# A change to a kernel

A Trainium2 kernel in raw Bass for eight cores. Each change is traced through the code before it is run; then its result is given, and at the end why.

## The inputs

From the reference program:

~~~python
kernel_name = 'mk_recurrent_d1_jaxref_2048_cbf732'
def setup_inputs(seed: int = 0):
    np.random.seed(seed)
    _w = jnp.asarray
    def _L0_attn_setup():
        import jax, jax.numpy as jnp
        import numpy as np
        D_MODEL = 2048
        NHEAD = 16
        LN_EPS = 1e-05
        key = jax.random.key(seed)
        ks = jax.random.split(key, 6)
        scale = 1.0 / np.sqrt(D_MODEL)
        return {'x': jax.random.normal(ks[0], (4, 4096, D_MODEL), dtype=jnp.float32), 'Wq': jax.random.normal(ks[1], (D_MODEL, D_MODEL), dtype=jnp.float32) * scale, 'Wv': jax.random.normal(ks[2], (D_MODEL, D_MODEL), dtype=jnp.float32) * scale, 'Wg': jax.random.normal(ks[3], (D_MODEL, D_MODEL), dtype=jnp.float32) * scale, 'Wo': jax.random.normal(ks[4], (D_MODEL, D_MODEL), dtype=jnp.float32) * scale, 'beta': jnp.full((NHEAD,), -0.2, dtype=jnp.float32), 'ln_g': jnp.ones((D_MODEL,), dtype=jnp.float32), 'ln_b': jnp.zeros((D_MODEL,), dtype=jnp.float32)}
    _L0_attn_in = _L0_attn_setup()
    def _L0_ffn_setup():
        import jax, jax.numpy as jnp
        import numpy as np
        DIM = 2048
        INNER = 4 * DIM
        EPS = 1e-05
        def simple_rms_norm(x):
            d = x.shape[-1]
            n = jnp.linalg.norm(x, axis=-1, keepdims=True)
            return x / jnp.maximum(n, 1e-12) * jnp.sqrt(jnp.asarray(d, x.dtype))
        def activation_quant(x):
            scale = 127.0 / jnp.clip(jnp.max(jnp.abs(x), axis=-1, keepdims=True), EPS)
            return jnp.clip(jnp.round(x * scale), -128, 127) / scale
        def weight_quant(w):
            scale = 1.0 / jnp.clip(jnp.mean(jnp.abs(w)), EPS)
            return jnp.clip(jnp.round(w * scale), -1, 1) / scale
        def ste(x, q):
            return x + jax.lax.stop_gradient(q - x)
        def bitlinear158(x, w):
            xn = simple_rms_norm(x)
            xq = ste(xn, activation_quant(xn))
            wq = ste(w, weight_quant(w))
            return jnp.einsum('bsi,oi->bso', xq, wq)
        key = jax.random.key(seed)
        k1, k2, k3 = jax.random.split(key, 3)
        x = jax.random.normal(k1, (4, 2048, DIM), dtype=jnp.float32)
        w1 = jax.random.normal(k2, (INNER, DIM), dtype=jnp.float32) * DIM ** (-0.5)
        w2 = jax.random.normal(k3, (DIM, INNER), dtype=jnp.float32) * INNER ** (-0.5)
        return {'x': x, 'w1': w1, 'w2': w2}
    _L0_ffn_in = _L0_ffn_setup()
    _d = {
        "L0_attn_x": _L0_attn_in["x"],
        "L0_attn_Wq": _L0_attn_in["Wq"],
        "L0_attn_Wv": _L0_attn_in["Wv"],
        "L0_attn_Wg": _L0_attn_in["Wg"],
        "L0_attn_Wo": _L0_attn_in["Wo"],
        "L0_attn_beta": _L0_attn_in["beta"],
        "L0_attn_ln_g": _L0_attn_in["ln_g"],
        "L0_attn_ln_b": _L0_attn_in["ln_b"],
        "L0_ffn_w1": _L0_ffn_in["w1"],
        "L0_ffn_w2": _L0_ffn_in["w2"],
    }
    _x0 = _d["L0_attn_x"]
    _d["L0_attn_x"] = jax.random.normal(jax.random.fold_in(jax.random.key(seed), 1), (2, 16384, 2048), dtype=_x0.dtype)
    del _x0
    return _d
~~~

## The kernel

This version passes the check below. Parts that the changes do not touch are left out, as marked.

~~~python
import numpy as np
import ml_dtypes
import concourse.bass as bass
import concourse.mybir as mybir
from concourse.bass_utils import run_bass_kernel_spmd
from contextlib import ExitStack
F32 = mybir.dt.float32
BF16 = mybir.dt.bfloat16
FP16 = mybir.dt.float16
FP8 = mybir.dt.float8e4
AF = mybir.ActivationFunctionType
ALU = mybir.AluOpType
AX = mybir.AxisListType
D = 2048
INNER = 8192
NCORE = 8
TOK = 4096
# ... lines 18 to 25 left out
Q, GV, GG, GO = 0, 1, 2, 3
NRING = 5
NPF = 12
NW1 = 13
NW2 = 8
# ... lines 31 to 38 left out
        self.sem, self.n, self.table = sem, 0, table
    def up(self, *name, k=1):
        self.n += k
        if name:
            self.table[name] = self.n
        return k
    def mark(self, *name):
        self.table[name] = self.n
    def at(self, *name):
        return self.table.get(name, 1)
# ... lines 49 to 52 left out
def weight_tasks(hf, st, s):
    out = []
    if hf == 0:
        out += [("a", base_of(ABS1, st) + u) for u in share(ABS1.get(st, 0), s)]
# ... lines 57 to 61 left out
    return [(c, n) for n in range(4) for c in range(4)] + [(c, n) for c in range(4, 16) for n in range(4)]
def steps(hf, st):
# ... lines 64 to 69 stand in the diff
    tb, p = divmod(g, 4)
    return 8 * tb + p, 8 * tb + 4 + p
# ... lines 72 to 77 left out
def _program(nc, tables):
# ... lines 79 to 82 left out
    W_d = [dt(name, [16, 128, D], F32, "ExternalInput") for name in ("Wq", "Wv", "Wg", "Wo")]
# ... lines 84 to 90 left out
    out_d = dt("out", [TOK, D], F32, "ExternalOutput")
# ... lines 92 to 95 left out
    h_d = dt("h_tok", [TOK, INNER], BF16, "Internal")
    with ExitStack() as ctx:
        base = (nc.sbuf_base + 63) // 64 * 64
        spot = [0]
        def at(name, width, dtyp, off):
            return nc.alloc_sbuf_tensor_at(name, [128, width], dtyp, offset=base + off)
        OX, OY, ORING, OZ, OP, OBG, OWP, OSM = 0, 65536, 131072, 151552, 167936, 176128, 192512, 205824
# ... lines 103 to 108 stand in the diff
        junk = at("junk", 2048, BF16, OZ + 4096 * NPF)
        zb = at("zb", 2048, BF16, OZ + 4096 * NPF)
        St = [at(f"St{i}", 512, F32, OP + 2048 * i) for i in range(2)]
        sqt = [at(f"sqt{i}", 512, F32, OP + 4096 + 2048 * i) for i in range(2)]
        gate = [at(f"gate{i}", 512, BF16, OP + 1024 * i) for i in range(4)]
        nrmt = [at(f"nrmt{i}", 512, F32, OP + 4096 + 2048 * i) for i in range(2)]
        sst = [at(f"sst{i}", 512, BF16, OP + 1024 * i) for i in range(4)]
# ... lines 116 to 121 left out
        xqT = [[at(f"xqTa{i}", 2048, FP16, OY + 57344 + 4096 * i) for i in range(2)],
               [at(f"xqTb{i}", 2048, FP16, OWP + 4096 + 4096 * i) for i in range(2)]]
        bg = [at(f"bg{i}", 2048, F32, OBG + 8192 * i) for i in range(2)]
        qb = at("qb", 3072, FP16, OWP)
        wst = [at(f"wst{i}", 3584, FP8, OWP + 6144 + 3584 * i) for i in range(2)]
        T1 = [at(f"T1_{p}", 2048, FP16, 14336 * p) for p in range(4)]
        T2 = [at(f"T2_{p}", 2048, FP16, 14336 * p + 4096) for p in range(4)]
        S1 = [at(f"S1_{p}", 1024, FP16, 14336 * p + 8192) for p in range(4)]
        S2 = [at(f"S2_{p}", 1024, FP16, 14336 * p + 10240) for p in range(4)]
        S4 = [at(f"S4_{p}", 1024, FP16, 14336 * p + 12288) for p in range(4)]
        spots = ([57344, 61440] + [OZ + 4096 * i for i in range(4)] + [OY + 4096 * i for i in range(5)] + [OP, OP + 4096])
        wf = [at(f"wf{i}", 4096, FP8, spots[i]) for i in range(NW1)]
        u = [at(f"u{i}", 2048, F32, 86016 + 8192 * i) for i in range(4)]
        m1s = [at(f"m1s{i}", 512, F32, 118784 + 2048 * i) for i in range(2)]
        u3s = [at(f"u3s{i}", 512, F32, 122880 + 2048 * i) for i in range(2)]
        u2s = [at(f"u2s{i}", 512, F32, 126976 + 2048 * i) for i in range(4)]
# ... lines 138 to 146 left out
        hs = [at(f"hs{i}", 4096, BF16, 114688 + 8192 * i) for i in range(3)]
# ... lines 148 to 151 left out
        cb = [at(f"cb{i}", 512, F32, 180224 + 2048 * i) for i in range(8)]
        xres = [at(f"xres{i}", 512, F32, 196608 + 2048 * i) for i in range(3)]
# ... lines 154 to 190 left out
        BASE = [small(f"BASE{i}", 64, BF16) for i in range(2)]
# ... lines 192 to 195 left out
        ps = [ctx.enter_context(nc.psum_tensor(f"ps{i}", [128, 512], F32)) for i in range(8)]
        psb = [t.bitcast(BF16) for t in ps]
        psh = [t.bitcast(FP16) for t in ps]
        def tally(name):
            return Tally(ctx.enter_context(nc.semaphore(name)), tables.setdefault(name, {}))
        T = tally("t_done")
        V = tally("v_done")
        S = tally("s_done")
        G = tally("g_done")
        CL = tally("consts_loaded")
        XS = [[tally(f"x_loaded{k}_{i}") for i in range(len(xs[k]))] for k in range(2)]
        XQ = [[tally(f"xq_stored{k}_{i}") for i in range(2)] for k in range(2)]
# ... lines 208 to 214 stand in the diff
        WF = [tally(f"w1_loaded{i}") for i in range(NW1)]
        HD = [tally(f"h_stored{i}") for i in range(3)]
        HL = [tally(f"h_loaded{i}") for i in range(3)]
# ... lines 218 to 224 stand in the diff
        def y_at(c, n):
            return y[:, 2048 * c + 512 * n:2048 * c + 512 * n + 512]
# ... lines 227 to 236 left out
        tasks = {}
        order_bg = []
        for hf in range(2):
            for st in range(4):
                for s in range(64):
                    if (hf, st) == (0, Q) or (hf, st) == (0, GO):
                        continue
                    for t in weight_tasks(hf, st, s):
                        tasks.setdefault((hf, st, s), []).append((len(order_bg),) + t)
                        order_bg.append(t)
# ... lines 247 to 252 stand in the diff
            if g >= 2:
                if order_bg[g - 2][0] == "a":
# ... lines 255 to 257 left out
        def units_of(piece):
            return [(QS[j % 2], QS[j % 2].at("u", j)) for j in (8 * piece + 6, 8 * piece + 7)]
        def sync(b):
            for dst, src in ((idb, idb_i), (idh, idh_i), (iota, iota_i), (beta, beta_i), (lng, lng_i), (lnb, lnb_i)):
                b.dma_start(out=dst[:, :], in_=src).then_inc(CL.sem, CL.up("all", k=16))
            def load_x(i):
                k, before = i // 16, lag(xs, i)
                if before is not None:
                    b.wait_ge(V.sem, V.at("xqm", before))
                    b.wait_ge(S.sem, S.at("xnm", before))
                elif k == 1:
                    b.wait_ge(V.sem, V.at("yg", 0, 63))
# ... lines 270 to 274 left out
                b.dma_start(out=xq_d[i], in_=of(xqT, i)[:, :]).then_inc(t.sem, t.up("xq", i, k=16))
            def load_bg(g, unit):
# ... lines 277 to 282 stand in the diff
                for k, i in enumerate(pair_tiles(g)):
                    if tb > 0:
                        b.wait_ge(T.sem, T.at("pfree", g - 4))
                    elif k == 0:
                        b.wait_ge(T.sem, T.at("mm", 1, GG, 63))
# ... lines 288 to 297 left out
            for hf in range(2):
                for st in range(4):
# ... lines 300 to 310 left out
                    if hf == 0 and st == GO:
                        store_xq(30)
                        store_xq(31)
            def load_w1(w):
                ic, k = (w // 7) % 8, w % 7
                if w >= NW1:
                    b.wait_ge(T.sem, T.at("wfree", w - NW1))
                elif w >= 11:
                    for i in range(4):
                        b.wait_ge(SS[i].sem, SS[i].at("s", 1, 60 + i))
                elif w >= 6:
                    b.wait_ge(T.sem, T.at("mm", 1, GO, 63))
                if w < 56:
                    for t, v in units_of(ic):
                        b.wait_ge(t.sem, v)
                b.dma_start(out=wf[w % NW1][:, :], in_=wq1_d[ic, SLOT[ORDER[k]]]
                            ).then_inc(WF[w % NW1].sem, WF[w % NW1].up("w", w, k=16))
            nw = 0
            for chunk in range(32):
                tb, ic = divmod(chunk, 8)
# ... lines 331 to 336 left out
                if tb > 0 and ic == 0:
                    load_pair(4 * tb + 2)
# ... lines 339 to 345 stand in the diff
                    b.wait_ge(S.sem, S.at("sq", 63, 1, 1))
                    b.wait_ge(V.sem, V.at("hmx", 63, 1, 1))
                    b.wait_ge(T.sem, T.at(P3, 63, 1))
                    if v == 2:
                        b.wait_ge(V.sem, V.at("hn2"))
# ... lines 351 to 365 stand in the diff
                b.dma_start(out=pf[i % NPF][:, :], in_=xp_d[128 * i:128 * i + 128, :]
                            ).then_inc(PF[i % NPF].sem, PF[i % NPF].up("p", i, k=16))
            def store_unit(j):
                b.wait_ge(V.sem, V.at("unit", j))
                if j < 64:
                    ic, kt = divmod(j, 8)
# ... lines 372 to 391 left out
            nxt = 16 + NRING - 1
            for hf in range(2):
                for st in range(4):
                    if hf == 0 and st == Q:
                        continue
                    for s in range(64):
                        r_now = ring(hf, st, s // 4)
                        if st == GV and s >= 4:
                            c, n = divmod(s, 4)
# ... lines 401 to 403 left out
                            b.tensor_tensor(tok(sumq, n), tok(sumq, n), sqt[s % 2][:, :], ALU.add
# ... lines 405 to 414 stand in the diff
                        if hf == 1 and s > 0:
                            store_units(hf, st, s - 1)
                        if st == GO:
                            o, t = divmod(s, 16)
                            i = 16 * hf + t
                            b.wait_ge(S.sem, S.at("ev", hf, GO, s))
# ... lines 421 to 427 left out
            def store_h(d, pr):
# ... lines 429 to 431 left out
                for k, t in enumerate(pair_tiles(4 * tb + p)):
                    dst = h_d[128 * t:128 * t + 128, :].rearrange("p (a f) -> p a f", a=2)[:, :, 512 * ic:512 * ic + 512]
                    b.dma_start(out=dst, in_=h[i][:, 1024 * k:1024 * k + 1024].rearrange("p (a f) -> p a f", a=2)
                                ).then_inc(HD[i].sem, HD[i].up("h", d, pr, k=16))
# ... lines 436 to 445 left out
            def ask(f):
# ... lines 447 to 453 stand in the diff
                for k in range(4):
                    b.wait_ge(SS[k].sem, SS[k].n)
                b.dma_start(out=xres[i][:, :], in_=x_d[128 * t:128 * t + 128, c0:c0 + 512]
                            ).then_inc(XR[i].sem, XR[i].up("x", f, k=16))
                b.dma_start(out=sin[i][:, :], in_=s_d[128 * t:128 * t + 128, c0:c0 + 512]
                            ).then_inc(SI[i].sem, SI[i].up("s", f, k=16))
            for f in range(3):
# ... lines 461 to 472 stand in the diff
            which, pr = divmod(q, 2)
            tiles = pair_tiles(2 * blk + pr)
            second, right = ((0, 0), (1, 1), (1, 0), (0, 1))[which]
            return tiles[second], 1024 * right + 512 * op
        def make_sums(b, own):
            def sums(g):
# ... lines 479 to 483 left out
                b.tensor_tensor(S1[p][:, :], T2[p][:, 0:1024], T2[p][:, 1024:2048], ALU.add).then_inc(V.sem, V.up("S1", g))
# ... lines 485 to 490 left out
        def vector(b):
# ... lines 492 to 502 left out
            def x_first(i):
# ... lines 504 to 512 left out
                b.tensor_scalar(fx[:, 0:1], mv[:, 1:2], LN_EPS, None, ALU.add).then_inc(V.sem, V.up())
# ... lines 514 to 522 left out
            def x_second(i):
# ... lines 524 to 529 left out
                b.scalar_tensor_tensor(fx[:, 8:9], fx[:, 6:7], 0.5, fx[:, 7:8], ALU.mult, ALU.add).then_inc(V.sem, V.up())
# ... lines 531 to 547 left out
                before = lag(xqm, i)
                if before is not None:
                    b.wait_ge(T.sem, T.at("xqt", before, 1))
# ... lines 551 to 553 left out
            def x_third(i):
                t = of(xqT, i)
                before = lag(xqT, i)
                if before is not None:
                    b.wait_ge(of(XQ, i).sem, of(XQ, i).at("xq", before))
# ... lines 559 to 562 left out
            def pref_stats(g):
# ... lines 564 to 571 left out
                for jj in range(2):
# ... lines 573 to 578 left out
                    b.bn_aggr(pmv[:, 2 * jj:2 * jj + 2], pbst[:, :]).then_inc(V.sem, V.up())
# ... lines 580 to 606 left out
            for k in range(4):
                own()
                b.reduce_sum(zsum[0:16, k:k + 1], ps[4 + k][0:16, :], AX.X).then_inc(V.sem, V.up())
# ... lines 610 to 619 left out
            b.tensor_copy(zT[:, :], ps[7][:, 0:256]).then_inc(V.sem, V.up("zT"))
            def unit(g, j):
# ... lines 622 to 643 left out
                b.tensor_scalar(w[:, 0:2048], qb[:, 512:2560], -1.0, None, ALU.add, saturate=False).then_inc(V.sem, V.up())
# ... lines 645 to 649 left out
            def weight_mean(k):
                b.wait_ge(S.sem, S.at("abs", 64 * k + 63))
# ... lines 652 to 659 left out
            for hf in range(2):
# ... lines 661 to 666 left out
                for s, (c, n) in enumerate(steps(hf, GV)):
                    if hf == 0 and n == 0:
                        b.wait_ge(T.sem, T.at("carry", c))
                        own()
                        b.tensor_copy(carry[:, c:c + 1], ps[4][:, c:c + 1]).then_inc(V.sem, V.up("carry", c))
                    b.wait_ge(T.sem, T.at("mm", hf, GV, s))
# ... lines 673 to 677 left out
                    b.tensor_tensor_scan(St[s % 2][:, :], lam[:, c:c + 1].broadcast_to([128, 512]), ps[s % 4][:, :],
                                         carry[:, c:c + 1] if n == 0 else St[(s - 1) % 2][:, 511:512],
                                         ALU.mult, ALU.add).then_inc(V.sem, V.up("scan", hf, s))
# ... lines 681 to 693 left out
                b.tensor_tensor(tok(sumy, 3), tok(sumy, 3), y_at(15, 3), ALU.add).then_inc(V.sem, V.up("sumy", hf, 63))
# ... lines 695 to 710 left out
                def gated(s):
# ... lines 712 to 714 left out
                    b.scalar_tensor_tensor(y_at(c1, n1), nrmt[s % 2][:, :], lnb[:, c1:c1 + 1], gate[s % 4][:, :],
                                           ALU.add, ALU.mult).then_inc(V.sem, V.up("yg", hf, s))
# ... lines 717 to 741 left out
            def add_max(d, pr):
                tb, ic, p = d // 16, (d // 2) % 8, 2 * (d % 2) + pr
                i = (2 * d + pr) % 3
                for k, t in enumerate(pair_tiles(4 * tb + p)):
                    b.wait_ge(S.sem, S.at("h", d, pr, k))
                    b.reduce_max(col(HM, 8 * t + ic), h[i][:, 1024 * k:1024 * k + 1024], AX.X, apply_absolute_value=True
                                 ).then_inc(V.sem, V.up("hmx", d, pr, k))
# ... lines 749 to 757 left out
            for d in range(64):
                for pr in range(2):
                    b.wait_ge(T.sem, T.at(P6, d, pr))
                    b.tensor_copy(u2s[2 * (d % 2) + pr][:, :], ps[2 * (d % 2) + pr][:, :]).then_inc(V.sem, V.up("u2s", d, pr))
                if d > 0:
                    add_max(d - 1, 0)
                for pr in range(2):
                    b.wait_ge(T.sem, T.at(P7, d, pr))
                    b.tensor_copy(u3s[pr][:, :], ps[2 * (d % 2) + pr][:, :]).then_inc(V.sem, V.up("u3s", d, pr))
# ... lines 767 to 790 left out
            b.wait_ge(S.sem, S.at("sq", 63, 1, 1))
# ... lines 792 to 799 left out
            b.scalar_tensor_tensor(fh[:, 64:96], fh[:, 64:96], 0.5, E2[:, :], ALU.mult, ALU.add).then_inc(V.sem, V.up())
# ... lines 801 to 814 left out
            def quantise(blk, q):
                g = 8 * blk + q
                k, pr, half = q // 4, (q // 2) % 2, q % 2
                t = pair_tiles(2 * blk + pr)[k]
                b.wait_ge(HL[g % 3].sem, HL[g % 3].at("h", g))
                b.tensor_scalar(hq[g % 3][:, :], hs[g % 3][:, :], col(AH, t), OFF, ALU.mult, ALU.add
                                ).then_inc(V.sem, V.up("hq", g))
            def turned(blk, k, jj):
                pr, kt = jj // 8, 8 * (jj % 8)
                tc = 32 * blk + 16 * k + jj
                b.wait_ge(T.sem, T.at("ht", tc))
# ... lines 826 to 828 left out
            def sum12(blk, pr):
                own()
                b.tensor_tensor(V1[pr][:, :], R2[pr][:, 0:4096], R2[pr][:, 4096:8192], ALU.add).then_inc(V.sem, V.up("s1", blk, pr))
# ... lines 832 to 839 left out
            def finish(f):
                q, i = f % 8, f % 3
                b.wait_ge(S.sem, S.at("silu", f))
                b.wait_ge(SI[i].sem, SI[i].at("s", f))
# ... lines 844 to 850 stand in the diff
            for q in range(8):
                k = q // 4
                for jj in range(4 * (q % 4), 4 * (q % 4) + 4):
                    turned(0, k, jj)
                if q + 3 < 8:
                    quantise(0, q + 3)
            for seg in range(16):
                blk, op = divmod(seg, 2)
                if op == 0:
                    if blk > 0:
                        for jj in range(8, 16):
# ... lines 862 to 880 stand in the diff
                            turned(blk + 1, 0, jj)
                        quantise(blk + 1, 3 + q)
# ... lines 883 to 888 stand in the diff
                finish(8 * seg + 1)
                if op == 1 and blk < 7:
                    for q in range(2):
                        for jj in range(4 * q, 4 * q + 4):
                            turned(blk + 1, 1, jj)
                        if q == 0:
                            quantise(blk + 1, 7)
# ... lines 896 to 901 stand in the diff
                finish(120 + q)
        def scalar(b):
# ... lines 904 to 912 left out
            def x_scale(i):
# ... lines 914 to 920 left out
                before = lag(xnm, i)
                if before is not None:
                    b.wait_ge(T.sem, T.at("xnt", before, 1))
# ... lines 924 to 945 left out
            def pref_base(g):
# ... lines 947 to 954 left out
                for jj in range(4):
                    b.activation(BASE[p][:, 16 * jj:16 * jj + 16], expc[p][:, 16 * jj:16 * jj + 16], AF.Exp,
                                 bias=pbias[p][:, jj:jj + 1]).then_inc(S.sem, S.up("base", g))
# ... lines 958 to 961 left out
            def evac(hf, st, s, c, n, bank):
                b.wait_ge(T.sem, T.at("mm", hf, st, s))
                if st == Q:
                    if hf == 1 and s == 0:
                        b.wait_ge(T.sem, T.at("mm", 0, GO, 63))
# ... lines 967 to 971 left out
                    b.activation(y_at(c, n), ps[bank][:, :], AF.Copy).then_inc(S.sem, S.up("ev", hf, st, s))
                elif st == GG:
                    if s >= 4:
                        b.wait_ge(V.sem, V.at("yg", hf, s - 4))
                    elif s == 0:
                        b.wait_ge(V.sem, V.at("yvar", hf, 3))
                    b.activation(gate[s % 4][:, :], ps[bank][:, :], AF.Silu).then_inc(S.sem, S.up("ev", hf, st, s))
                else:
                    if s >= 4:
                        b.wait_ge(SS[s % 4].sem, SS[s % 4].at("s", hf, s - 4))
                    elif s == 0:
                        b.wait_ge(V.sem, V.at("yg", hf, 63))
                    b.activation(sst[s % 4][:, :], ps[bank][:, :], AF.Copy).then_inc(S.sem, S.up("ev", hf, st, s))
            def weights(key):
                for g, kind, j in tasks.get(key, ()):
                    b.wait_ge(bg_loaded(g).sem, bg_loaded(g).at("bg", g))
                    if kind == "a":
                        b.activation(bg[g % 2][:, :], bg[g % 2][:, :], AF.Abs, accum_out=absw[:, j:j + 1]
                                     ).then_inc(S.sem, S.up("abs", j))
# ... lines 991 to 1048 left out
            def m1(d, pr):
# ... lines 1050 to 1052 left out
                b.activation(m1s[pr][:, :], ps[2 * (d % 2) + pr][:, :], AF.Copy).then_inc(S.sem, S.up("m1s", d, pr))
# ... lines 1054 to 1056 left out
            def second(d, pr):
# ... lines 1058 to 1060 left out
                if n >= 3:
                    b.wait_ge(HD[i].sem, HD[i].at("h", (n - 3) // 2, (n - 3) % 2))
                    b.wait_ge(V.sem, V.at("hmx", (n - 3) // 2, (n - 3) % 2, 1))
# ... lines 1064 to 1067 left out
                for k, t in enumerate(pair_tiles(4 * tb + p)):
                    own()
                    b.activation(hsq[:, :], h[i][:, 1024 * k:1024 * k + 1024], AF.Square, accum_out=col(HS, 8 * t + ic)
                                 ).then_inc(S.sem, S.up("sq", d, pr, k))
            m1(0, 0)
            m1(0, 1)
            for d in range(64):
# ... lines 1075 to 1086 left out
                for pr in range(2):
                    v = u[2 * (d % 2) + pr]
                    b.wait_ge(T.sem, T.at(P4, d, pr))
                    b.activation(v[:, 1024:1536], ps[2 * (d % 2) + pr][:, :], AF.Gelu, scale=e1_of(d, pr, 1)
# ... lines 1091 to 1094 left out
                    b.activation(v[:, 0:1024], v[:, 0:1024], AF.Gelu, scale=e1_of(d, pr, 0)).then_inc(S.sem, S.up("g", d, pr))
            second(63, 0)
# ... lines 1097 to 1129 stand in the diff
                    b.wait_ge(T.sem, T.at(P1, "d", seg, pr))
# ... lines 1131 to 1153 stand in the diff
                    b.activation(n1s[pr][:, :], ps[pr][:, :], AF.Copy).then_inc(S.sem, S.up("n3s", seg, pr))
                for pr in range(2):
                    b.wait_ge(V.sem, V.at("c22", "d", seg, pr))
                    silu(8 * seg + 2 + pr, cb[2 + pr])
# ... lines 1158 to 1165 stand in the diff
        def tensor(b):
            b.wait_ge(CL.sem, CL.at("all"))
            b.wait_ge(V.sem, V.at("init"))
            def turn_n(i):
                b.wait_ge(S.sem, S.at("xnm", i))
                for hb in range(2):
# ... lines 1172 to 1175 left out
                    for k in range(8):
                        c = 8 * hb + k
                        mm = b.transpose(psb[2 + hb][:, 128 * k:128 * k + 128], of(xnm, i)[:, 128 * c:128 * c + 128], idb[:, :])
                    mm.then_inc(T.sem, T.up("xnt", i, hb))
            def turn_q(i):
                b.wait_ge(V.sem, V.at("xqm", i))
                for hb in range(2):
                    b.wait_ge(S.sem, S.at("xne", i, hb))
                    for k in range(8):
                        c = 8 * hb + k
                        mm = b.transpose(psh[2 + hb][:, 128 * k:128 * k + 128], of(xqm, i)[:, 128 * c:128 * c + 128], idh[:, :])
                    mm.then_inc(T.sem, T.up("xqt", i, hb))
            def pref_group(g):
                b.wait_ge(S.sem, S.at("base", g))
                for jj in range(4):
                    i = 4 * g + jj
                    for k in range(4):
                        mm = b.matmul(ps[4 + k][0:16, :], BASE[g % 2][:, 16 * jj:16 * jj + 16],
                                      pf[i % NPF][:, 512 * k:512 * k + 512], start=(i == 0), stop=(i == NPT - 1))
                    mm.then_inc(T.sem, T.up("pt", i))
# ... lines 1196 to 1204 stand in the diff
                    T.mark("blk", r)
            order = q0_steps()
# ... lines 1207 to 1230 left out
            for dc in range(16):
                mm = b.matmul(ps[7][:, 16 * dc:16 * dc + 16], zb[0:16, 128 * dc:128 * dc + 128], idb[0:16, 0:16],
                              start=True, stop=True)
            mm.then_inc(T.sem, T.up("ztr"))
            b.wait_ge(V.sem, V.at("zT"))
            for hf in range(2):
                if hf == 1:
                    for s, (c, n) in enumerate(steps(1, Q)):
# ... lines 1239 to 1244 left out
                        else:
                            b.wait_ge(S.sem, S.at("ev", 0, GO, 63))
# ... lines 1247 to 1249 left out
                for s, (c, n) in enumerate(steps(hf, GV)):
                    r = ring(hf, GV, c)
                    if s >= 4:
                        b.wait_ge(V.sem, V.at("scan", hf, s - 4))
                    else:
# ... lines 1255 to 1265 stand in the diff
                for s, (c, n) in enumerate(steps(hf, GG)):
                    if s >= 4:
# ... lines 1268 to 1281 left out
                for s in range(0, 64, 2):
                    o, t0 = divmod(s, 16)
                    bank = OB[s // 2 % 3]
                    if s >= 6:
                        b.wait_ge(S.sem, S.at("ev", hf, GO, s - 5))
                    else:
                        b.wait_ge(S.sem, S.at("ev", hf, GG, 63))
                        b.wait_ge(V.sem, V.at("yvar", hf, 3))
                    if o == 0:
# ... lines 1291 to 1303 stand in the diff
                                mm.then_inc(T.sem, T.up())
# ... lines 1305 to 1309 left out
            b.matmul(ps[2][:, 0:1], ones[:, :], wcol[:, 1:2], start=True, stop=True).then_inc(T.sem, T.up("wtot", 1))
# ... lines 1311 to 1313 left out
            def burst(k, d):
# ... lines 1315 to 1318 left out
                for pr in range(2):
# ... lines 1320 to 1322 left out
                    if k == P1:
                        bank = x
                        if d >= 2:
                            b.wait_ge(S.sem, S.at("c21", d - 2, pr))
                        else:
                            b.wait_ge(S.sem, S.at("ev", 1, GO, 63))
                            b.wait_ge(V.sem, V.at("wmean", 1))
                        b.wait_ge(TL[2 * p].sem, TL[2 * p].at("t", g))
                    elif k == P2:
                        bank = 6 + pr
                        if d > 0:
                            b.wait_ge(V.sem, V.at("c11", d - 1, pr))
                    elif k == P6:
                        bank = x
                        b.wait_ge(S.sem, S.at("m1s", d, pr))
                        b.wait_ge(V.sem, V.at("S2", g))
                    elif k == P5:
                        bank = 4 + pr
# ... lines 1341 to 1343 left out
                    elif k == P7:
                        bank = x
                        b.wait_ge(V.sem, V.at("u2s", d, pr))
                        b.wait_ge(V.sem, V.at("S3", g))
                    elif k == P4:
                        bank = x
                        b.wait_ge(V.sem, V.at("u3s", d, pr))
                    else:
                        bank = 4 + pr
                        b.wait_ge(V.sem, V.at("c22", d, pr))
                        b.wait_ge(V.sem, V.at("S4", g))
                    for kt in range(8):
                        mm = b.matmul(ps[bank][:, :], operand(k, p, kt), wf[w % NW1][:, 512 * kt:512 * kt + 512],
                                      start=(k in (P1, P2, P5) and kt == 0), stop=(k in (P2, P4, P3) and kt == 7),
                                      skip_group_check=True)
                    mm.then_inc(T.sem, T.up(k, d, pr))
# ... lines 1360 to 1374 left out
            def turn_h(blk, k, jj):
# ... lines 1376 to 1381 left out
                for i in range(8):
                    k0 = 128 * (8 * (jj % 4) + i)
                    mm = b.transpose(psh[6 + tc % 2][:, 128 * i:128 * i + 128], hq[g % 3][:, k0:k0 + 128], idh[:, :])
                mm.then_inc(T.sem, T.up("ht", tc))
# ... lines 1386 to 1390 left out
            for seg in range(16):
                blk, op = divmod(seg, 2)
                for k in ORDER:
                    for kp in range(4):
                        v = 28 * seg + 4 * ORDER.index(k) + kp
                        b.wait_ge(WG[v % NW2].sem, WG[v % NW2].at("w", v))
                        for pr in range(2):
                            bank = {P1: 0, P6: 0, P7: 0, P4: 0, P2: 2, P5: 4, P3: 4}[k] + pr
# ... lines 1399 to 1421 left out
                            for j in range(8):
                                mm = b.matmul(ps[bank][:, :], operand2(k, pr, 8 * kp + j), wg[v % NW2][:, 512 * j:512 * j + 512],
                                              start=(k in (P1, P2, P5) and kp == 0 and j == 0),
                                              stop=(k in (P2, P4, P3) and kp == 3 and j == 7), skip_group_check=True)
                            if pr == 1:
                                mm.then_inc(T.sem, T.up("vfree", v))
                            elif kp == 3:
                                mm.then_inc(T.sem, T.up())
                            if kp == 3:
                                T.mark(k, "d", seg, pr)
                            slot = 2 * kp + pr
# ... lines 1433 to 1484 left out
        in_maps.append(dict(shared, xr=xc, xpref=pref))
# ... lines 1486 to 1495 left out
~~~

## The check

Each version is built for the chip and then run in the instruction-level simulator with its race detector on. The run must end, and the outputs must be finite and agree with the reference within bounds. A version can fail by a data race, a semaphore race, a deadlock, NaN or inf, wrong values, a read of memory that it has not written, or a refusal by the build. The simulator fills memory that was never written with NaN and refuses most reads of bytes that still belong to an earlier tile.

## Change 1, to the kernel above

~~~diff
--- before.py
+++ after.py
@@ -64,6 +64,21 @@
     if hf == 0 and st == Q:
         return q0_steps()
     return [(c, n) for c in range(16) for n in range(4)]
+def weight_slots():
+    slot, before, held, nxt = [], [], {}, 0
+    for r in range(128):
+        hf, st, q = r // 64, r // 16 % 4, r % 16
+        if st == GO and 5 <= q < 9:
+            k = NRING + 4 * hf + q - 5
+        elif st == GO and q >= 14:
+            k = slot[r - 9]
+        else:
+            k = nxt % NRING
+            nxt += 1
+        slot.append(k)
+        before.append(held.get(k))
+        held[k] = r
+    return slot, before
 def ring(hf, st, piece):
     return 64 * hf + 16 * st + piece
 def pair_tiles(g):
@@ -103,6 +118,9 @@
         xn = at("xn", 32768, BF16, OX)
         y = at("y", 32768, BF16, OY)
         wr = [at(f"wr{i}", 2048, BF16, ORING + 4096 * i) for i in range(NRING)]
+        wr += [at(f"wra{i}", 2048, BF16, OBG + 4096 * i) for i in range(4)]
+        wr += [at(f"wrb{i}", 2048, BF16, OZ + 4096 * i) for i in range(4)]
+        wslot, wprev = weight_slots()
         sumy = at("sumy", 2048, F32, OZ)
         sumq = at("sumq", 2048, F32, OZ + 8192)
         pf = [at(f"pf{i}", 2048, BF16, OZ + 4096 * i) for i in range(NPF)]
@@ -208,7 +226,7 @@
         PF = [tally(f"pref_loaded{i}") for i in range(NPF)]
         BG = [tally(f"bg_loaded{i}") for i in range(2)]
         BF = [tally(f"bg_loaded_f{i}") for i in range(2)]
-        RG = [tally(f"ring_loaded{i}") for i in range(NRING)]
+        RG = [tally(f"ring_loaded{i}") for i in range(NRING + 8)]
         QS = [tally(f"quant_stored{i}") for i in range(2)]
         SS = [tally(f"s_stored{i}") for i in range(4)]
         TL = [tally(f"pair_loaded{i}") for i in range(8)]
@@ -218,7 +236,7 @@
         WG = [tally(f"w2_loaded{i}") for i in range(NW2)]
         XR = [tally(f"res_loaded{i}") for i in range(3)]
         SI = [tally(f"s_loaded{i}") for i in range(3)]
-        OS = [tally(f"out_stored{i}") for i in range(3)]
+        OS = [tally(f"out_stored{i}") for i in range(8)]
         OB = ((0, 1), (4, 5), (6, 7))
         def xn_at(c, n):
             return xn[:, 2048 * c + 512 * n:2048 * c + 512 * n + 512]
@@ -247,6 +265,7 @@
         for d in range(64):
             tasks[("f1", d)] = [(len(order_bg), "q", 64 + d)]
             order_bg.append(("q", 64 + d))
+        g_half1 = min(t[0][0] for k, t in tasks.items() if k[0] == 1)
         def bg_loaded(g):
             return (BG if g < tasks[("f1", 0)][0][0] else BF)[g % 2]
         def bg_free(b, g):
@@ -277,6 +296,8 @@
                 bg_free(b, g)
                 if g < 2:
                     b.wait_ge(T.sem, T.at("pz", NPT // 4 - 1))
+                elif g in (g_half1, g_half1 + 1):
+                    b.wait_ge(T.sem, T.at("mm", 0, GO, 63))
                 b.dma_start(out=bg[g % 2][:, :], in_=w12_d[unit]).then_inc(bg_loaded(g).sem, bg_loaded(g).up("bg", g, k=16))
             def load_pair(g):
                 tb, p = divmod(g, 4)
@@ -339,7 +360,39 @@
                     load_pair(4 * tb + 3)
             for j in (126, 127):
                 b.wait_ge(QS[j % 2].sem, QS[j % 2].at("u", j))
+            def load_h(g):
+                blk, q = divmod(g, 8)
+                k, pr, half = q // 4, (q // 2) % 2, q % 2
+                t = pair_tiles(2 * blk + pr)[k]
+                if g >= 3:
+                    b.wait_ge(T.sem, T.at("ht", 4 * (g - 3) + 3))
+                else:
+                    b.wait_ge(V.sem, V.at("hmx", 63, 1, 1))
+                    b.wait_ge(S.sem, S.at("sq", 63, 1, 1))
+                if g == 2:
+                    b.wait_ge(HD[0].sem, HD[0].at("h", 63, 0))
+                if q == 0:
+                    d = min(63, 16 * ((2 * blk + 1) // 4) + 15)
+                    for dd in (d - 1, d):
+                        for pp in range(2):
+                            i = (2 * dd + pp) % 3
+                            b.wait_ge(HD[i].sem, HD[i].at("h", dd, pp))
+                b.dma_start(out=hs[g % 3][:, :], in_=h_d[128 * t:128 * t + 128, 4096 * half:4096 * half + 4096]
+                            ).then_inc(HL[g % 3].sem, HL[g % 3].up("h", g, k=16))
+            def piece_of(tc):
+                blk, jj = divmod(tc, 32)
+                if jj >= 24:
+                    return 56 * blk + (jj - 24) // 2
+                return 56 * (blk - 1) + 28 + (8 + jj // 2 if jj < 16 else 24 + (jj - 16) // 2)
+            for g in range(3):
+                load_h(g)
+            follow = {}
+            for g in range(11, 64):
+                follow.setdefault(piece_of(4 * (g - 3) + 3) + NW2, []).append(g)
             for v in range(8 * 56):
+                if v == NW2:
+                    for g in range(3, 11):
+                        load_h(g)
                 if v >= NW2:
                     b.wait_ge(T.sem, T.at("vfree", v - NW2))
                 else:
@@ -351,15 +404,21 @@
                 op, k, kp = (v // 28) % 2, (v // 4) % 7, v % 4
                 b.dma_start(out=wg[v % NW2][:, :], in_=wq2_d[op, SLOT[ORDER[k]], kp]
                             ).then_inc(WG[v % NW2].sem, WG[v % NW2].up("w", v, k=16))
-            for i in range(3):
-                b.wait_ge(OS[i].sem, OS[i].at("o", 125 + (i + 1) % 3))
+                for g in follow.get(v, ()):
+                    load_h(g)
+            for q in range(8):
+                b.wait_ge(OS[q].sem, OS[q].at("o", 120 + q))
         def pool(b):
             def load_w(r):
                 hf, st, piece = r // 64, r // 16 % 4, r % 16
-                if r >= NRING:
-                    b.wait_ge(T.sem, T.at("blk", r - NRING))
-                b.dma_start(out=wr[r % NRING][:, :], in_=W_d[st][piece]
-                            ).then_inc(RG[r % NRING].sem, RG[r % NRING].up("w", r, k=16))
+                if wprev[r] is not None:
+                    b.wait_ge(T.sem, T.at("blk", wprev[r]))
+                elif r >= NRING and hf == 0:
+                    b.wait_ge(S.sem, S.at("abs", 63))
+                elif r >= NRING:
+                    b.wait_ge(V.sem, V.at("yg", 1, 63))
+                b.dma_start(out=wr[wslot[r]][:, :], in_=W_d[st][piece]
+                            ).then_inc(RG[wslot[r]].sem, RG[wslot[r]].up("w", r, k=16))
             def load_pref(i):
                 if i >= NPF:
                     b.wait_ge(T.sem, T.at("pt", i - NPF))
@@ -405,10 +464,8 @@
                                             ).then_inc(G.sem, G.up("sumq", hf, s))
                         if st != GO:
                             limit = r_now + NRING if s % 4 == 0 else 0
-                        elif s % 16 == 15:
-                            limit = ring(hf, GO, 4 * (s // 16) + 3) + NRING + 1
                         else:
-                            limit = r_now + NRING if s == 0 else 0
+                            limit = ring(hf, GO, {0: 9, 15: 13, 31: 16, 47: 19}.get(s, 0))
                         while nxt < min(128, limit):
                             load_w(nxt)
                             nxt += 1
@@ -447,7 +504,7 @@
                 t, c0 = fin_place(f)
                 i = f % 3
                 if f >= 3:
-                    b.wait_ge(OS[i].sem, OS[i].n)
+                    b.wait_ge(V.sem, V.at("out", f - 3))
                 else:
                     for j in (126, 127):
                         b.wait_ge(QS[j % 2].sem, QS[j % 2].at("u", j))
@@ -461,12 +518,12 @@
                 ask(f)
             for f in range(128):
                 t, c0 = fin_place(f)
-                i = f % 3
+                q = f % 8
                 b.wait_ge(V.sem, V.at("out", f))
-                b.dma_start(out=out_d[128 * t:128 * t + 128, c0:c0 + 512], in_=xres[i][:, :]
-                            ).then_inc(OS[i].sem, OS[i].up("o", f, k=16))
                 if f + 3 < 128:
                     ask(f + 3)
+                b.dma_start(out=out_d[128 * t:128 * t + 128, c0:c0 + 512], in_=cb[q][:, :]
+                            ).then_inc(OS[q].sem, OS[q].up("o", f, k=16))
         def fin_place(f):
             seg, q = divmod(f, 8)
             blk, op = divmod(seg, 2)
@@ -844,7 +901,10 @@
                 b.tensor_tensor(cb[q][:, :], cb[q][:, :], sin[i][:, :], ALU.mult).then_inc(V.sem, V.up("fm", f))
                 b.wait_ge(XR[i].sem, XR[i].at("x", f))
                 b.wait_ge(V.sem, V.at("fm", f))
-                b.tensor_tensor(xres[i][:, :], xres[i][:, :], cb[q][:, :], ALU.add).then_inc(V.sem, V.up("out", f))
+                b.tensor_tensor(cb[q][:, :], cb[q][:, :], xres[i][:, :], ALU.add).then_inc(V.sem, V.up("out", f))
+            def cb_free(q, seg):
+                if seg > 0:
+                    b.wait_ge(OS[q].sem, OS[q].at("o", 8 * (seg - 1) + q))
             own()
             for q in range(3):
                 quantise(0, q)
@@ -862,19 +922,20 @@
                             turned(blk, 1, jj)
                     sum12(blk, 0)
                     sum12(blk, 1)
-                elif blk < 7:
+                if seg > 0:
+                    for q in range(2, 8):
+                        finish(8 * (seg - 1) + q)
+                if op == 1 and blk < 7:
                     for q in range(3):
                         quantise(blk + 1, q)
                 for pr in range(2):
                     b.wait_ge(T.sem, T.at(P2, "d", seg, pr))
                     b.wait_ge(S.sem, S.at("n1s", seg, pr))
+                    cb_free(pr, seg)
                     b.tensor_tensor(cb[pr][:, :], ps[2 + pr][:, :], n1s[pr][:, :], ALU.add).then_inc(V.sem, V.up("c11", "d", seg, pr))
                 if op == 0:
                     sum34(blk, 0)
                     sum34(blk, 1)
-                if seg > 0:
-                    for q in range(2, 8):
-                        finish(8 * (seg - 1) + q)
                 if op == 1 and blk < 7:
                     for q in range(4):
                         for jj in range(4 * q, 4 * q + 4):
@@ -883,6 +944,7 @@
                 for pr in range(2):
                     b.wait_ge(T.sem, T.at(P5, "d", seg, pr))
                     b.wait_ge(S.sem, S.at("n3s", seg, pr))
+                    cb_free(2 + pr, seg)
                     b.tensor_tensor(cb[2 + pr][:, :], ps[4 + pr][:, :], n1s[pr][:, :], ALU.add
                                     ).then_inc(V.sem, V.up("c22", "d", seg, pr))
                 finish(8 * seg)
@@ -896,6 +958,7 @@
                 for pr in range(2):
                     b.wait_ge(T.sem, T.at(P3, "d", seg, pr))
                     b.wait_ge(S.sem, S.at("n2s", seg, pr))
+                    cb_free(6 + pr, seg)
                     b.tensor_tensor(cb[6 + pr][:, :], ps[4 + pr][:, :], n2s[pr][:, :], ALU.add
                                     ).then_inc(V.sem, V.up("c12", "d", seg, pr))
             for q in range(2, 8):
@@ -1097,33 +1160,12 @@
             second(63, 1)
             b.wait_ge(V.sem, V.at("hn2"))
             b.activation(fh[:, 64:96], fh[:, 32:64], AF.Sqrt).then_inc(S.sem, S.up("hnrm"))
-            def load_h(blk, q):
-                g = 8 * blk + q
-                k, pr, half = q // 4, (q // 2) % 2, q % 2
-                t = pair_tiles(2 * blk + pr)[k]
-                if g >= 3:
-                    b.wait_ge(T.sem, T.at("ht", 4 * (g - 3) + 3))
-                else:
-                    b.wait_ge(V.sem, V.at("hmx", 63, 1, 1))
-                    b.wait_ge(S.sem, S.at("sq", 63, 1, 1))
-                if g == 2:
-                    b.wait_ge(HD[0].sem, HD[0].at("h", 63, 0))
-                if q == 0:
-                    d = min(63, 16 * ((2 * blk + 1) // 4) + 15)
-                    for dd in (d - 1, d):
-                        for pp in range(2):
-                            i = (2 * dd + pp) % 3
-                            b.wait_ge(HD[i].sem, HD[i].at("h", dd, pp))
-                b.dma_start(out=hs[g % 3][:, :], in_=h_d[128 * t:128 * t + 128, 4096 * half:4096 * half + 4096]
-                            ).then_inc(HL[g % 3].sem, HL[g % 3].up("h", g, k=16))
             def silu(f, src):
                 q = f % 8
                 t, c0 = fin_place(f)
                 if src is not cb[q] and f >= 8:
-                    b.wait_ge(V.sem, V.at("out", f - 8))
+                    b.wait_ge(OS[q].sem, OS[q].at("o", f - 8))
                 b.activation(cb[q][:, :], src[:, :], AF.Silu, scale=col(E2, t)).then_inc(S.sem, S.up("silu", f))
-            for q in range(8):
-                load_h(0, q)
             for seg in range(16):
                 blk, op = divmod(seg, 2)
                 for pr in range(2):
@@ -1131,23 +1173,14 @@
                     if seg > 0:
                         b.wait_ge(V.sem, V.at("c22", "d", seg - 1, pr))
                     b.activation(n1s[pr][:, :], ps[pr][:, :], AF.Copy).then_inc(S.sem, S.up("n1s", seg, pr))
-                if op == 0 and blk < 7:
-                    for q in range(3):
-                        load_h(blk + 1, q)
                 for pr in range(2):
                     b.wait_ge(V.sem, V.at("c11", "d", seg, pr))
                     silu(8 * seg + pr, cb[pr])
-                if op == 1 and blk < 7:
-                    load_h(blk + 1, 3)
-                    load_h(blk + 1, 4)
                 for pr in range(2):
                     b.wait_ge(T.sem, T.at(P6, "d", seg, pr))
                     if seg > 0:
                         b.wait_ge(V.sem, V.at("c12", "d", seg - 1, pr))
                     b.activation(n2s[pr][:, :], ps[pr][:, :], AF.Copy).then_inc(S.sem, S.up("n2s", seg, pr))
-                if op == 1 and blk < 7:
-                    load_h(blk + 1, 5)
-                    load_h(blk + 1, 6)
                 for pr in range(2):
                     b.wait_ge(T.sem, T.at(P7, "d", seg, pr))
                     b.wait_ge(V.sem, V.at("c11", "d", seg, pr))
@@ -1158,8 +1191,6 @@
                 for pr in range(2):
                     b.wait_ge(T.sem, T.at(P4, "d", seg, pr))
                     silu(8 * seg + 4 + pr, ps[pr])
-                if op == 1 and blk < 7:
-                    load_h(blk + 1, 7)
                 for pr in range(2):
                     b.wait_ge(V.sem, V.at("c12", "d", seg, pr))
                     silu(8 * seg + 6 + pr, cb[6 + pr])
@@ -1196,9 +1227,9 @@
                 T.mark("pz", g)
             def project(hf, st, s, c, n, bank):
                 r = ring(hf, st, c)
-                b.wait_ge(RG[r % NRING].sem, RG[r % NRING].at("w", r))
+                b.wait_ge(RG[wslot[r]].sem, RG[wslot[r]].at("w", r))
                 for dc in range(16):
-                    mm = b.matmul(ps[bank][:, :], wr[r % NRING][:, 128 * dc:128 * dc + 128], xn_at(dc, n),
+                    mm = b.matmul(ps[bank][:, :], wr[wslot[r]][:, 128 * dc:128 * dc + 128], xn_at(dc, n),
                                   start=(dc == 0), stop=(dc == 15))
                 mm.then_inc(T.sem, T.up("mm", hf, st, s))
                 if n == 3:
@@ -1255,11 +1286,11 @@
                         b.wait_ge(S.sem, S.at("ev", hf, Q, 63))
                         b.wait_ge(V.sem, V.at("xqe", 16 * hf + 15, 1))
                     if hf == 0 and n == 0:
-                        b.wait_ge(RG[r % NRING].sem, RG[r % NRING].at("w", r))
+                        b.wait_ge(RG[wslot[r]].sem, RG[wslot[r]].at("w", r))
                         if c > 0:
                             b.wait_ge(V.sem, V.at("carry", c - 1))
                         for dc in range(16):
-                            mm = b.matmul(ps[4][:, c:c + 1], wr[r % NRING][:, 128 * dc:128 * dc + 128],
+                            mm = b.matmul(ps[4][:, c:c + 1], wr[wslot[r]][:, 128 * dc:128 * dc + 128],
                                           zT[:, 16 * dc + c:16 * dc + c + 1], start=(dc == 0), stop=(dc == 15))
                         mm.then_inc(T.sem, T.up("carry", c))
                     project(hf, GV, s, c, n, s % 4)
@@ -1291,13 +1322,13 @@
                         b.wait_ge(V.sem, V.at("yg", hf, 60 + t0 // 4))
                     for dg in range(4):
                         r = ring(hf, GO, 4 * o + dg)
-                        b.wait_ge(RG[r % NRING].sem, RG[r % NRING].at("w", r))
+                        b.wait_ge(RG[wslot[r]].sem, RG[wslot[r]].at("w", r))
                         for pr in range(2):
                             for j in range(4):
                                 dc = 4 * dg + j
                                 k0 = 2048 * dc + 128 * (t0 + pr)
                                 mm = b.matmul(ps[bank[pr]][:, :], y[:, k0:k0 + 128],
-                                              wr[r % NRING][:, 512 * j:512 * j + 512], start=(dc == 0), stop=(dc == 15))
+                                              wr[wslot[r]][:, 512 * j:512 * j + 512], start=(dc == 0), stop=(dc == 15))
                             if dg == 3:
                                 mm.then_inc(T.sem, T.up("mm", hf, GO, s + pr))
                             elif pr == 1 and t0 == 14:
~~~

### Trace

1. Hunks in order.
- `weight_slots` adds slot and previous-holder tables for 128 pieces.
- `wr` grows from 5 to 13 tiles: `wra` at OBG, `wrb` at OZ.
- `RG` grows to 13 semaphores and `OS` to 8.
- `load_bg` gains a wait for `g_half1` and `g_half1 + 1`.
- `load_h` moves from the scalar queue to sync, woven among the `wg` loads by `follow`.
- `load_w` uses `wslot`/`wprev`, with new first-use waits; GO limits change.
- `ask` waits `out` instead of `OS`; results now leave from `cb[q]`, with `cb_free`.
- Vector `finish` calls move earlier; `silu` waits `OS`.
- Matmul reads use `wslot`.

2. Slots by hand. Pieces taking the `nxt` branch are all except q 5..8, 14, 15 of GO. In half 0, Q, GV and GG use counts 0..47. GO pieces 0..4 use counts 48..52, slots 3,4,0,1,2. Pieces 5..8 take slots 5..8. Pieces 9..13 take counts 53..57, slots 3,4,0,1,2, whose previous holders are pieces 0..4. Pieces 14 and 15 take `slot[r - 9]`, slots 5 and 6, held before by 5 and 6. Half 1 is alike with slots 9..12, and 9, 10 for pieces 14, 15. Producer and consumer both index by `wslot[r]`, so data and semaphore names agree.

3. Can `load_w` block pool for ever? At GO s=0 the limit is piece 9, so 4..8 load. At s=15 it is 13: pieces 9..12 wait on the blocks of 0..3, which end with o=0. At s=31 it is 16: pieces 13, 14, 15 wait on 4, 5, 6, finished in o=1. At s=47 it is 19: the next half's 0..2 wait on pieces 9..11, finished in o=2. Each needed block belongs to a group already being evacuated at that step. No cycle arises here.

4. First use of `wra`, OBG = 176128 for 16384 bytes, exactly `bg[0]` and `bg[1]`. The wait is `b.wait_ge(S.sem, S.at("abs", 63))`. `weight_mean` treats 64 units as one group, and `hf == 0` builds "a" tasks. The count in `ABS1` is left out. The next `bg` load, `g_half1`, waits `T.at("mm", 0, GO, 63)`, after the last matmul that reads slots 5 and 6; the other parity waits too. The bytes are covered. Whether sync issues that load ahead of x loads which tensor needs inside GO lies in lines 300 to 310, which are left out.

5. First use of `wrb`, OZ = 151552 to 167936, exactly `sumy` and `sumq`. The wait is `V.at("yg", 1, 63)`, the last gated step, so the statistics are dead. The front of the buffer's life closes.

6. Back of that life: who writes OZ next? `spots = ([57344, 61440] + [OZ + 4096 * i for i in range(4)] + ...`, so `wf[2]..wf[5]` are at OZ, OZ+4096, OZ+8192, OZ+12288, 4096 bytes each. `wr[9]..wr[12]` are 2048 BF16, 4096 bytes each, at the same four offsets. They coincide byte for byte.

7. What does `load_w1(w)` wait for at w=2..5? `w >= NW1` is false, `w >= 11` is false, and `elif w >= 6: b.wait_ge(T.sem, T.at("mm", 1, GO, 63))` is false. Only `units_of(0)` remains: the stores of units 6 and 7. These say that quantised weights are in DRAM, nothing about tensor reading OZ. The diff does not touch this function. Under the old layout the `mm 1 GO 63` wait was for w=6..10, at OY where `y` lives; OZ held no operand of the GO matmuls, so w=2..5 needed no such wait. The new layout makes OZ one.

8. Could an earlier wait on the sync queue cover it? The first `load_pair` waits `T.at("mm", 1, GG, 63)`, the end of GG, before any GO matmul. Background loads of half 1 also precede on that queue, and `bg_free` orders each after the task two before. At best such a chain reaches a scalar or vector task near the end of GO. Tensor reads `wr[9]` for piece 14 and `wr[10]` for piece 15 up to the last pair, s=62 and 63 (o=3, dg=2 and 3). A chain through `evac` would have to include step 63 to close this for both. Lines 288 to 310 and 331 to 336 are left out; no printed line does it. The explicit test at w=6 suggests that mm 1 GO 63 has not yet been waited for when w=2..5 are issued.

9. Consequence: the DMA of `wf[2]`/`wf[3]` into OZ is unordered with tensor's reads of `wr[9]`/`wr[10]`. It may also be unordered with pool's loads of pieces 14 and 15 into those slots. The Trainium skill's DMA page says that DMAs are ordered only by completion semaphores, so program position on other queues gives nothing.

10. `load_h` on sync. For g=3..10 it is issued at v=8 and waits up to `ht` 31; `piece_of(31)` = 3, inside v 0..7 already issued. g=11 waits `ht` 35, `piece_of` = 28+8+1 = 37, placed after v=45, whose own load waits `vfree` 37. No stall cycle shows. The first three keep their `hmx`, `sq` and `HD` waits, moved whole.

11. Output path. `finish` writes `cb[q]`, marks `out`, and pool stores `cb[q]` with its own `OS[q]`. Rewriters: vector for q 0..3, 6, 7 through `cb_free`, scalar for q 4, 5 through `silu`'s `OS` wait, with `src` in PSUM. Seg 1, q=6: store 6 follows `finish(6)`, now early in seg 1, ahead of `cb_free(6, 1)`. `ask(f)` waits `out` f-3, after both `sin` and `xres` are read. Closed, each semaphore having one store in flight. The end waits `OS[q]` for 120+q cover all eight.

12. Weighing: the slot schedule, output path and `load_h` order hold as printed. One fault stands: GO weights of half 1 share OZ with `wf[2..5]`, whose loads do not wait for `mm 1 GO 63`. A chain through omitted background loads might order it, which leaves some chance. A hang from the `g_half1` wait on sync is a lesser possibility. The forecast is a data race between the w1 loads and the last GO matmuls.

Verdict before the run: it fails with a data race (chance of passing: 33 in 100).

### Result

The version failed with a data race.

~~~text
RaceCondition: Single-core race (core 0)
WRITE(wf2_130) without proper synchronization with prior op READ(wrb0_54) which is PE instruction #9842, but this WRITE is only synchronized with PE instructions through #9793. The current op is SDMA packets on HWDGE queue of SP (qSPDynamicHW) engines 0,1,2,3,4,5,6,7,8,9,10,11,12,13,14,15 (#272 on engine 0).
Prior Instruction I-33124 :  PE Matmult out=[dt.float32@ps0_set:[[512, 128], [1, 512]]] in=[dt.bfloat16@wrb0_54_set:[[2048, 128], [1, 512]], dt.bfloat16@y_44_set+17920:[[32768, 128], [1, 128]]] start_tensor_calc=False stop_tensor_calc=False tile_size=(128, 128) tile_position=(0, 0) 
Current Instruction I-817 :  SP DMACopy out=[dt.float8e4@wf2_130_set:[[4096, 128], [1, 4096]]] in=[dt.float8e4@wq1_set+1572864:[[4096, 128], [1, 4096]]] queue=qSPDynamicHW mode=Copy oob_is_err=True cce_op=AluOpType.bypass single_packet=False ant_dge_precooked=True  update:S[w1_loaded2]+=16
~~~

## Trying a fix

Steps 6 to 9 found this. `wf2` is `load_w1(2)`; `wrb0` is `wr[9]`. Offset 17920 gives dc=8, t=12, so PE #9842 reads piece 14 at s=60; the WRITE is ordered only through #9793. Loads 2 to 5 need the last GO matmul; their shared branch supplies it.

~~~diff
--- before.py
+++ after.py
@@ -340,5 +340,5 @@
                     for i in range(4):
                         b.wait_ge(SS[i].sem, SS[i].at("s", 1, 60 + i))
-                elif w >= 6:
+                elif w >= 2:
                     b.wait_ge(T.sem, T.at("mm", 1, GO, 63))
                 if w < 56:
~~~

The wait for `mm 1 GO 63` follows every read of `wr[9]` to `wr[12]`, and those reads follow their loads, so all four overlapping tiles are covered. Load 6 already waited for this count on the same queue, so a deadlock would need something that GO requires between loads 2 and 6, which is unlikely. The larger risk is a second race hidden in the moved `load_h` or the `cb` stores, which the trace found closed. Chance of passing: 84 in 100.

The patched version passed the check.

The run confirms that `elif w >= 2:` cures the fault with no deadlock; the patched version was not run on a chip. "Loads 2 to 5 need the last GO matmul" holds strictly for 3 alone: `wf[2]` covers `wrb0`, last read for piece 14 at dg=2 of the last pair, and `wf[4]` and `wf[5]` cover `wrb2` and `wrb3`, last read for pieces 7 and 8, before o=3 begins. The calls of `load_w1` are left out. If they issue the loads in number order, as `nw = 0` suggests, the wait at load 2 already holds loads 3 to 5 behind it on the sync queue, and their own waits add no order. The other hunks passed together, none tested alone.

## Why change 1 failed

The deciding rule, from the code and the message: a DMA that overwrites an operand must wait for the matmul that last reads it. In the kernel before the change OZ held `sumy` and `sumq`, which no GO matmul reads. A chip could be harmed too: here tensor's matmuls and the DMA that sync issues are ordered only by semaphores, so the weights could change under the matmul.

The trace in hindsight. The forecast was right, and steps 6 and 7 decided it.

Step 8 left open whether an earlier wait on sync, in left-out lines, covers the read; the message settles that the order falls short of it. Step 9's further suspicion, against pool's own loads of pieces 14 and 15, is not borne out. Tensor waits for both loads already at t0=0 of o=3. A pair of steps has 32 matmuls, and the last ordered instruction comes 49 before the one in the message, which is at t0=12. So it comes after those waits, and the write was ordered after both loads.

Steps 4 and 8 rested on left-out lines. The possible hang from the `g_half1` wait, named in step 12, is answered in the simulator: the patched version leaves that wait alone and passed.

To carry over. When a buffer ring grows into a region whose old contents died early, list every later tile at those offsets and check that its first write is ordered after the new last reader, by its own wait or by a chain of waits.
